# A change to a kernel

A Trainium2 kernel in Tile. Each change is traced through the code before it is run; then its result is given, and at the end why.

## The inputs

The reference program's inputs, by name, type and shape:

~~~text
x: float32 [64, 1024, 14, 14]
L0_conv_w1: float32 [256, 1024, 1, 1]
L0_conv_b1: float32 [256]
L0_conv_g1: float32 [256]
L0_conv_be1: float32 [256]
L0_conv_w2: float32 [256, 256, 3, 3]
L0_conv_b2: float32 [256]
L0_conv_g2: float32 [256]
L0_conv_be2: float32 [256]
L0_conv_w3: float32 [1024, 256, 1, 1]
L0_conv_b3: float32 [1024]
L0_conv_g3: float32 [1024]
L0_conv_be3: float32 [1024]
L0_conv_residual_scale: float32 [1]
L1_conv_w1: float32 [256, 1024, 1, 1]
L1_conv_b1: float32 [256]
L1_conv_g1: float32 [256]
L1_conv_be1: float32 [256]
L1_conv_w2: float32 [256, 256, 3, 3]
L1_conv_b2: float32 [256]
L1_conv_g2: float32 [256]
L1_conv_be2: float32 [256]
L1_conv_w3: float32 [1024, 256, 1, 1]
L1_conv_b3: float32 [1024]
L1_conv_g3: float32 [1024]
L1_conv_be3: float32 [1024]
L1_conv_residual_scale: float32 [1]
~~~

## The kernel

This version passes the check below. Parts that the changes do not touch are left out, as marked.

~~~python
import itertools
from contextlib import ExitStack
from functools import partial
import concourse.bass as bass
import concourse.tile as tile
from concourse import masks, mybir
from concourse._compat import with_exitstack
FP = mybir.dt.float32
AF = mybir.ActivationFunctionType
ALU = mybir.AluOpType
P = 128
N, C, H, W = 64, 1024, 14, 14
HW = H * W
M = 256
CS = C // P
MS = M // P
G = 2
T = N // G
PX = G * HW
WH = W // 2
EPS = 1e-5
NPX = N * HW
CH = 2
NZT = 6
FIRST, LAST = 7, 0
RUN = 3 * P
STEP = 4 * RUN
STEPS = (NPX - (FIRST + LAST) * CH * P) // STEP
LAG = 14
GI = 8
NG = N // GI
GPX = GI * HW
RT, NF = 4, 6
LINE = GI * W
BUFS = dict(ua=3, ub=3, t=2, r=4, sums=3, diffs=4, v=3, ls=3, f=2)
PARTS = 5
LAST_PARTS = 3, 4, 0
FOUR = 0, 2, 3, 4, 5
NKS = [4 if i in FOUR else 5 for i in range(NF)]
NK = max(NKS)
FSTEPS = 11
D1D2, D0, D3, D1, D2 = range(5)
SUM, DIFF, D0M2, D3M1 = range(4)
ODD, EVEN = range(2)
COLUMNS = "odd", "even"
B1, G1, BE1, B2, G2, BE2 = (MS * i for i in range(6))
B3, G3, BE3 = (6 * MS + CS * i for i in range(3))
RS = 6 * MS + 3 * CS
NPAR = RS + 1
@with_exitstack
def bottlenecks(ctx: ExitStack, tc: tile.TileContext, x, w1s, w2s, w3s, pars, out):
    nc = tc.nc
    keep = ctx.enter_context(tc.tile_pool(name="keep", bufs=1))
    small = ctx.enter_context(tc.tile_pool(name="small", bufs=2))
    dram = ctx.enter_context(tc.tile_pool(name="dram", bufs=1, space=bass.MemoryType.DRAM))
    y_all = keep.tile([P, MS, NPX], FP, tag="y", name="y")
    y_grp = y_all.rearrange("p s (g h l) -> p s g h l", g=NG, h=H)
    mids = [dram.tile([P, CS * PX], FP, tag=f"mid{t}", name=f"mid{t}") for t in range(T)]
    us = [
        [dram.tile([P, MS, MS, NKS[i], P], FP, tag=f"u{b}_{i}", name=f"u{b}_{i}") for i in range(NF)]
        for b in range(2)
    ]
    def two(t, s):
        j = t % (GI // G)
        return y_grp[:, s, t // (GI // G), :, j * G * W : (j + 1) * G * W]
    class Psum:
        def __init__(self, scope, cycle, **bufs):
            self.pool = scope.enter_context(tc.tile_pool(name="psum", bufs=1, space=bass.MemoryType.PSUM))
            self.cycle, self.bufs = itertools.cycle(cycle), bufs
        def tile(self, n=PX, tag=None):
            tag = tag or next(self.cycle)
            return self.pool.tile([P, 512], FP, tag=tag, name=tag, bufs=self.bufs.get(tag, 1))[:, :n]
    def load_x(pool, b, t, parts=1):
        xt = pool.tile([P, CS, PX], FP, tag="x", name=f"x_{b}_{t}")
        n = CS // parts
        for i in range(parts):
            nc.sync.dma_start(
                out=xt[:, i * n : (i + 1) * n, :].rearrange("p s f -> p (s f)"),
                in_=(x[t] if b == 0 else mids[t])[:, i * n * PX : (i + 1) * n * PX],
            )
        return xt
    def load_w1(pool, b, queue):
        w = pool.tile([P, MS, 2, CS // 2, P], FP, tag="w1", name=f"w1_{b}")
        n = CS // 2
        for h, o in itertools.product(range(2), range(MS)):
            step = n // 2 if b == h == o == 0 else n
            for s in range(0, n, step):
                queue.dma_start(out=w[:, o, h, s : s + step], in_=w1s[b][:, o, h, s : s + step])
        return w
    def sums_tile(pool, n):
        return pool.tile([P, n, 4 * CS // 2 * P], FP, tag="ws", name="ws")
    def combine(a, s):
        s = s.rearrange("p (i s m) -> p i s m", i=4, m=P)
        s = [s[:, i] for i in range(4)]
        tc.keep_in_program_order(nc.vector.tensor_add(s[0], a[1][0], a[1][1]))
        nc.vector.tensor_sub(s[1], s[0], a[0][0])
        tc.keep_in_program_order(nc.vector.tensor_sub(s[2], a[0][0], a[1][0]))
        nc.vector.tensor_sub(s[3], a[0][1], s[1])
        return a, s
    def combine_w1(w, s):
        return combine([[w[:, o, h] for h in range(2)] for o in range(MS)], s)
    def combine_w3(w, s):
        n = CS // 2
        return combine([[w[:, k, o * n : (o + 1) * n] for k in range(MS)] for o in range(2)], s)
    def load_w3(pool, b):
        w = pool.tile([P, MS, CS, P], FP, tag="w3", name=f"w3_{b}")
        nc.sync.dma_start(out=w, in_=w3s[b])
        return w
    def matmul(*args, **kw):
        tc.keep_in_program_order(nc.tensor.matmul(*args, **kw))
    def filters(pieces, spare):
        first, second = spare
        n, w = 4 * P, 3 * P
        def view(v, a, k):
            return v[:, a * P : (a + k) * P].rearrange("p (k m) -> p k m", m=P)
# ... lines 116 to 119 left out
        def load(piece):
            b, s, o = piece
            g = second[:, len(loads) % 2 * 3 * w :][:, : 3 * w]
            nc.sync.dma_start(out=g.rearrange("p (r m) -> p r m", r=3), in_=w2s[b][:, s, o])
            loads.append(g.rearrange("p (r k m) -> p r k m", r=3, m=P))
        def run(ins):
            tc.keep_in_program_order(ins)
        def sums(to, a, b, op):
            run(nc.vector.tensor_tensor(to, a, b, op))
        def sums_with(to, a, by, b):
            run(nc.vector.scalar_tensor_tensor(to, a, by, b, ALU.mult, ALU.add))
# ... lines 131 to 134 left out
            def scaled(v, by):
                act(v, v, AF.Copy, scale=by)
            def out(i, u, a=0):
                nc.gpsimd.dma_start(out=us[b][i][:, s, o, a : a + u.shape[1]], in_=u)
# ... lines 139 to 178 left out
    class Seven:
        def bank(self, tag):
            return self.psum.tile(self.n, self.prefix + tag)
        def p1(self):
            self.y = self.bank("y")
            yield from self.product(self.y, self.a[0][0], self.b[0][0], True)
            self.after1()
        def p2(self):
            self.x = self.bank("x")
            yield from self.product(self.x, self.a[0][1], self.b[1][0], True)
            self.after2()
        def p3(self):
            yield from self.product(self.p, self.s[3], self.b[1][1], False)
            self.after3()
        def p4(self):
            yield from self.product(self.y, self.a[1][1], self.t4, False)
            self.after4()
        def p5(self):
            self.p = self.bank("p")
            yield from self.product(self.p, self.s[0], self.t1, True)
            self.after5()
        def p6(self):
            yield from self.product(self.y, self.s[1], self.t2, False)
            self.after6()
        def p7(self):
            yield from self.product(self.y, self.s[2], self.t3, False)
            self.after7()
        def last(self):
            yield from self.p3()
            yield from self.p4()
    def stream(items, beside=lambda: None):
        before = None
# ... lines 211 to 228 left out
        before.end()
    def act(*args, **kw):
        tc.keep_in_program_order(nc.scalar.activation(*args, **kw))
    class Conv1(Seven):
        prefix = "a"
        def __init__(self, psum, pool, xs, ts, w1, par, stats):
            self.psum, self.pool, self.ts, self.par, self.stats = psum, pool, ts, par, stats
            self.a, self.s = w1
            self.n = n = len(xs) * PX // 2
            px = [slice(0, n)] * 2 if len(xs) == 2 else [slice(0, n), slice(n, 2 * n)]
            self.b = [
                [xt[:, h * CS // 2 : (h + 1) * CS // 2, p] for xt, p in zip((xs[0], xs[-1]), px)] for h in range(2)
            ]
        def sum(self, i):
            return self.pool.tile([P, CS // 2, self.n], FP, tag=f"at{i}", name=f"at{i}")
        def product(self, bank, w, b, start):
            n = CS // 2
            for i in range(n):
                matmul(bank, w[:, i, :], b[:, i, :], start=start and i == 0, stop=i == n - 1, skip_group_check=True)
                yield
        def saved(self, tag):
            v = self.pool.tile([P, self.n], FP, tag=tag, name=tag)
            act(v, self.y, AF.Copy)
            return v
        def last(self):
            yield from self.p4()
            yield from self.p3()
        def end(self):
            if self.ts[-1] == T - 1 - len(self.ts):
                summarize(self.stats, T // 2 - 1, T - len(self.ts), PX)
        def result(self, o, i, bank, more=None):
            bias = self.par[:, B1 + o : B1 + o + 1]
            if len(self.ts) == 2:
# ... lines 262 to 272 left out
        def after1(self):
            self.u1 = self.saved("au1")
            self.t1, self.t2, self.t3 = (self.sum(i) for i in range(1, 4))
            nc.vector.tensor_sub(self.t3, self.b[1][1], self.b[0][1])
            nc.vector.tensor_add(self.t2, self.t3, self.b[0][0])
            nc.vector.tensor_sub(self.t1, self.b[0][1], self.b[0][0])
        def after2(self):
            self.result(0, 0, self.x, self.u1)
        def after3(self):
            self.result(0, 1, self.p, self.u2)
        def after4(self):
            self.result(1, 0, self.y)
        def after5(self):
            pass
        def after6(self):
            self.u2 = self.saved("au2")
            self.t4 = self.sum(4)
            nc.vector.tensor_sub(self.t4, self.b[1][0], self.t2)
        def after7(self):
            self.result(1, 1, self.p, self.saved("au3"))
    def column_sums(pool, ys, n):
        sums = []
        for i in range(4):
            v = pool.tile([P, n], FP, tag=f"ct{i}", name=f"ct{i}", bufs=2 if i > 1 else 1)
            sums.append(v.rearrange("p (h l) -> p h l", l=G * W))
        t1, t2, t3, t4 = sums
        nc.vector.tensor_sub(t3, ys[1][1], ys[0][1])
        nc.vector.tensor_add(t2, t3, ys[0][0])
        nc.vector.tensor_sub(t1, ys[0][1], ys[0][0])
        nc.vector.tensor_sub(t4, ys[1][0], t2)
        return sums
    class Conv3(Seven):
        prefix = "c"
        def __init__(self, psum, pool, xt, q, n, ys, sums, w3, aff, to):
            self.psum, self.pool, self.xt, self.n = psum, pool, xt, n
            self.o, self.to = (q, q + CS // 2), to
            (a, s), (self.scale, self.shift) = w3, aff
            self.a, self.s = [[w[:, q] for w in row] for row in a], [w[:, q] for w in s]
            self.b, (self.t1, self.t2, self.t3, self.t4) = ys, sums
            self.u12 = pool.tile([P, 2 * n], FP, tag="cu12", name="cu12", bufs=2)
        def product(self, bank, w, b, start):
            matmul(
                bank.rearrange("p (h l) -> p h l", l=G * W), w, b, start=start, stop=True, skip_group_check=True
            )
            yield
        def saved(self, v, row):
            o = self.o[row]
            act(v, self.y, AF.Identity, scale=self.scale[:, o : o + 1])
            return v
        def part(self, row, i):
            return self.xt[:, self.o[row], i * self.n : (i + 1) * self.n]
        def add(self, row, i, bank):
            o, v = self.o[row], self.part(row, i)
            nc.vector.scalar_tensor_tensor(v, bank, self.scale[:, o : o + 1], v, ALU.mult, ALU.add)
        def relu(self, row):
            o = self.o[row]
            v = self.xt[:, o, :]
            act(v, v, AF.Relu, bias=self.shift[:, o : o + 1])
        def after1(self):
            self.saved(self.u12[:, : self.n], 0)
        def after6(self):
            self.saved(self.u12[:, self.n :], 0)
        def after2(self):
            self.add(0, 0, self.x)
        def after5(self):
            self.add(1, 1, self.p)
        def after7(self):
            u3 = self.saved(self.pool.tile([P, self.n], FP, tag="cu3", name="cu3", bufs=2), 1)
            nc.gpsimd.tensor_add(self.part(1, 1), self.part(1, 1), u3)
        def after3(self):
            self.add(0, 1, self.p)
            v = self.xt[:, self.o[0], :]
            nc.gpsimd.tensor_add(v, v, self.u12)
        def after4(self):
            self.add(1, 0, self.y)
        def end(self):
            for row in range(2):
                self.relu(row)
            if self.to is not None:
                nc.scalar.dma_start(out=self.to, in_=self.xt.rearrange("p s f -> p (s f)"))
    class Conv3Pair(Conv3):
        def part(self, row, i):
            return self.xt[i][:, self.o[row], :]
        def after3(self):
            self.add(0, 1, self.p)
            for i in range(2):
                v = self.part(0, i)
                nc.gpsimd.tensor_add(v, v, self.u12[:, i * self.n : (i + 1) * self.n])
        def end(self):
            for i in range(2):
                o, v = self.o[0], self.part(0, i)
                act(v, v, AF.Relu, bias=self.shift[:, o : o + 1])
        def go_out(self):
            for i in range(2):
                o, v = self.o[1], self.part(1, i)
                tc.keep_in_program_order(
                    nc.vector.tensor_scalar(v, v, self.shift[:, o : o + 1], 0.0, ALU.add, ALU.max)
                )
            q, step = self.o[0], CS // 2
            for i in range(2):
                nc.sync.dma_start(
                    out=self.to[i].rearrange("p (s f) -> p s f", s=CS)[:, q::step, :], in_=self.xt[i][:, q::step, :]
                )
    def plain_conv1(psum, t, xt, a, par, stats):
        banks = [psum.tile() for o in range(MS)]
        for h in range(2):
            for o, ps in enumerate(banks):
                for s in range(CS // 2):
                    matmul(ps, a[o][h][:, s], xt[:, h * CS // 2 + s], start=h + s == 0, stop=h + s == CS // 2)
        for o, ps in enumerate(banks):
            y = two(t, o)
            nc.scalar.activation(
                y, ps.rearrange("p (h l) -> p h l", h=H), AF.Identity, bias=par[:, B1 + o : B1 + o + 1]
            )
            nc.vector.bn_stats(stats[:, o, t, :], y)
    def norm(s, y, aff, act=nc.scalar.activation):
        scale, shift = aff
        act(y, y, AF.Relu, bias=shift[:, s : s + 1], scale=scale[:, s : s + 1])
    def norm_vector(s, y, aff, less=0.0):
        scale, shift = aff
        tc.keep_in_program_order(
            nc.vector.tensor_scalar(y, y, scale[:, s : s + 1], shift[:, s : s + 1], ALU.mult, ALU.add)
        )
        tc.keep_in_program_order(nc.vector.tensor_scalar(y, y, 0.0, less, ALU.max, ALU.add))
    def conv2(psum, pool, b, par, aff, affine_of, stats):
        order = (1, 2), (3, 4), (NF - 1, 0)
        pairs = [(g, p) for g in range(NG) for p in order]
        each = list(itertools.product(range(MS), range(MS)))
        for tag in COLUMNS * 2:
            n = MS * RT * GI * WH
            matmul(psum.tile(n, tag), ident, ident[:, :1].to_broadcast([P, n]), start=True, stop=True)
        full = RT - 1
        moments = small.tile([P, MS, 2, NG - 1], FP, tag="moments", name="moments")
        center = small.tile([P, MS], FP, tag="center", name="center")
        first_stats = pool.tile([P, MS, PARTS, nc.vector.BN_STATS_DIM], FP, tag="first_stats", name="first_stats")
        idle = pool.tile([P, GPX], FP, tag="idle", name="idle")
        def rows(g, s, k, first, end):
            return y_grp[:, s, g, 4 * first + k - 1 : 4 * end + k - 4 : 4, :]
        def new(tag, tiles=RT):
            v = pool.tile([P, MS * RT * LINE], FP, tag=tag, name=tag, bufs=BUFS.get(tag, 1))
            return v[:, : MS * tiles * LINE].rearrange("p (s r l) -> p s r l", s=MS, r=tiles)
        def last(to, g, k, by, s=slice(0, MS)):
            nc.scalar.activation(to[:, s, RT - 1, :], y_grp[:, s, g, 4 * (RT - 1) + k - 1, :], AF.Copy, scale=by)
        def stt(to, a, by, c):
            return nc.vector.scalar_tensor_tensor(to, a, by, c, ALU.mult, ALU.add)
        def combine(g, pair, before=None):
            ra, rb = (new("r", full if pair[0] == 3 else RT) for i in range(2))
            def ready(i, r):
                lines = (full if i in (3, 4) else RT) * GI
                r = r.rearrange("p s r (i w) -> p s (r i) w", i=GI)
                def half(tag):
                    return pool.tile([P, MS, RT * GI, WH], FP, tag=tag, name=tag, bufs=BUFS[tag])[:, :, :lines]
                sums, diffs = half("sums"), None
                nc.vector.tensor_add(sums, r[:, :, :, WH:], r[:, :, :, :WH])
                if i in FOUR:
                    diffs = half("diffs")
                    nc.gpsimd.tensor_sub(diffs, r[:, :, :, :WH], r[:, :, :, WH:])
                    v = pool.tile([P, MS * RT * GI * W], FP, tag="v", name="v", bufs=BUFS["v"])
                    v = v[:, : MS * lines * W].rearrange("p (s l c) -> p s l c", s=MS, c=W)
                    q = r.rearrange("p s l (q c) -> p (s l) q c", q=2)
                    nc.vector.tensor_sub(
                        v[:, :, :, 1 : W - 1].rearrange("p s l (q c) -> p (s l) q c", q=2),
                        q[:, :, :, 1:], q[:, :, :, : WH - 1],
                    )
                    nc.scalar.activation(v[:, :, :, 0], r[:, :, :, 0], AF.Copy)
                    nc.scalar.activation(v[:, :, :, W - 1], r[:, :, :, W - 1], AF.Copy, scale=-1.0)
                    r = v
                first = g == 0 and i == order[0][0]
                u = {}
                for tag, a, e in (("ub", 1, NKS[i]), ("ua", 0, 1)) if first else (("ua", 0, 1), ("ub", 1, NKS[i])):
                    n = MS * MS * (NK - 1 if a else 1) * P
                    v = pool.tile([P, n], FP, tag=tag, name=tag, bufs=BUFS[tag])
# ... lines 445 to 450 left out
                    u[a] = v
                return Products(i, lines, r, sums, diffs, u, first)
            def run(ins):
                if before is not None:
                    tc.keep_in_program_order(ins)
            both = slice(0, MS)
            if pair[0] == 1:
                t1, t2 = new("t"), new("t")
                slots = [both] if before is None else [slice(s, s + 1) for s in reversed(range(MS))]
                for part in slots:
                    if before is not None:
                        before(part.start)
                    last(t1, g, 2, -3.0, part)
                    last(t2, g, 1, -3.0, part)
                    for s in range(part.start, part.stop):
                        run(stt(t1[:, s, :full], rows(g, s, 2, 0, full), -4.0, rows(g, s, 4, 0, full)))
                        run(stt(t2[:, s, :full], rows(g, s, 1, 0, full), -4.0, rows(g, s, 3, 0, full)))
                    run(nc.vector.tensor_add(ra[:, part], t1[:, part], t2[:, part]))
                yield ready(1, ra)
                nc.vector.tensor_sub(rb, t1, t2)
                yield ready(2, rb)
            elif pair[0] == 3:
                t3, t4 = (new("t", full) for i in range(2))
                for t, k in ((t3, 4), (t4, 3)):
                    ins = nc.vector.tensor_sub(t, rows(g, both, k, 0, full), rows(g, both, k - 2, 0, full))
                    if g == 0:
                        tc.keep_in_program_order(ins)
# ... lines 478 to 481 left out
            else:
                last(ra, g, 2, -4.0)
                last(rb, g, 1, -1.0)
                for s in range(MS):
                    stt(rb[:, s, :full], rows(g, s, 3, 0, full), -5.0, rows(g, s, 5, 0, full))
                    stt(ra[:, s, :full], rows(g, s, 2, 0, full), -5.0, rows(g, s, 4, 0, full))
                for s in range(MS):
                    stt(rb[:, s, :full], rows(g, s, 1, 0, full), 4.0, rb[:, s, :full])
                yield ready(NF - 1, rb)
                for s in range(MS):
                    stt(ra[:, s, 1:], rows(g, s, 0, 1, RT), 4.0, ra[:, s, 1:])
                yield ready(0, ra)
        class Products:
            def __init__(self, i, lines, r, sums, diffs, u, first):
                self.i, self.lines, self.n = i, lines, lines * WH
                self.r, self.sums, self.diffs, self.u, self.first = r, sums, diffs, u, first
                self.four = i in FOUR
            def bank(self, tag):
                return psum.tile(MS * self.n, tag).rearrange("p (o n) -> p o n", o=MS)
            def filter(self, s, o, k):
                return self.u[1][:, s, o, k - 1] if k else self.u[0][:, s, o, 0]
            def whole(self, tag, k, v):
                to = self.bank(tag)
                for o, s in each:
                    matmul(
                        to[:, o], self.filter(s, o, k), v[:, s].rearrange("p l c -> p (l c)"),
                        start=(s == 0), stop=(s == MS - 1),
                    )
                return to
            def biased(self, to, m):
                for v in to:
                    if self.i == 1:
                        for o in range(MS):
                            nc.scalar.activation(v[:, o], m[:, o], AF.Identity, bias=par[:, B2 + o : B2 + o + 1])
                    else:
                        nc.scalar.activation(v, m, AF.Copy)
            def later(self, k, v, op):
                l = self.whole("l", k, v)
                ls = pool.tile([P, MS * RT * GI * WH], FP, tag="ls", name="ls", bufs=BUFS["ls"])
                self.ls, self.op = ls[:, : MS * self.n].rearrange("p (o n) -> p o n", o=MS), op
                self.biased([self.ls], l)
            def start(self):
                self.ls = None
                self.banks = {q: self.bank(COLUMNS[q]) for q in (EVEN, ODD)}
                if not self.first:
                    self.biased(self.banks.values(), self.whole("m", 0, self.sums))
            def middle(self):
                if self.four:
                    self.later(DIFF, self.diffs, ALU.subtract)
            def columns(self, *qs):
                r = self.r
                if self.four:
                    parts = {ODD: [(0, WH, D3M1, r[:, :, :, WH:])], EVEN: [(0, WH, D0M2, r[:, :, :, :WH])]}
                else:
                    parts = {
                        ODD: [(0, WH, D1, r[:, :, :, WH:]), (0, WH - 1, D3, r[:, :, :, WH + 1 :])],
                        EVEN: [(0, WH, D2, r[:, :, :, :WH]), (1, WH, D0, r[:, :, :, : WH - 1])],
                    }
                steps = [(q, o, part, s) for q in qs for o in range(MS) for part in parts[q] for s in range(MS)]
# ... lines 541 to 543 left out
                for q, o, (a, e, k, v), s in steps:
                    to = self.banks[q][:, o].rearrange("p (l c) -> p l c", c=WH)[:, :, a:e]
                    matmul(
                        to, self.filter(s, o, k), v[:, s], start=self.first and q not in opened, stop=True,
                        skip_group_check=True,
                    )
                    opened.add(q)
                if self.first:
                    self.later(0, self.sums, ALU.add)
            def column(self, q, v=None):
                v = self.banks[q] if v is None else v
                return v.rearrange("p o (l c) -> p (o l) c", c=WH)
            def add(self, q, to, v):
                nc.vector.tensor_tensor(to, v, self.column(q, self.ls), ALU.add if q == EVEN else self.op)
        def half(f, q):
            return f.rearrange("p o r (i q c) -> p q (o r i) c", i=GI, q=2)[:, q]
        def outputs(c):
            f = new("f", c.lines // GI)
            for q in c.banks:
                c.add(q, half(f, q), c.column(q))
            return f
        def finish():
            for g in range(NG):
                out_rows = [y_grp[:, :, g, k::4, :] for k in range(4)]
                to = {0: first_stats, NG - 1: stats[:, :, 1:]}.get(g)
                def stat(k, lines):
                    if to is first_stats or to is not None and k in LAST_PARTS:
                        for o in range(MS):
                            nc.vector.bn_stats(to[:, o, k if to is first_stats else LAST_PARTS.index(k), :], lines[:, o])
                ca = yield
                fa = None if ca.ls is None else outputs(ca)
                fb = outputs((yield))
                a, d = new("fa"), new("fb")
                if fa is not None:
                    nc.vector.tensor_add(a, fa, fb)
                    nc.vector.tensor_sub(d, fa, fb)
                else:
                    for q in ca.banks:
                        nc.vector.tensor_tensor(half(a, q), ca.column(q), half(fb, q), ALU.add)
                        nc.vector.tensor_tensor(half(d, q), ca.column(q), half(fb, q), ALU.subtract)
                fa = outputs((yield))
                fb = outputs((yield))
                c, e = new("fc", full), fa
                nc.vector.tensor_add(c, fa, fb)
                nc.vector.tensor_sub(e, fa, fb)
                a3, d3 = (v[:, :, :full] for v in (a, d))
                for o in range(MS):
                    stt(out_rows[1][:, o, :full], e[:, o], 2.0, d3[:, o])
                    stt(out_rows[2][:, o], c[:, o], 4.0, a3[:, o])
                nc.vector.tensor_add(a3, a3, c)
                stt(d3, e, 8.0, d3)
                stat(1, out_rows[1][:, :, :full])
                stat(2, out_rows[2])
                if g == NG - 1:
                    for o in range(MS):
                        lines = y_grp[:, o, g, 1 : 1 + 4 * full].rearrange("p (r k) l -> p r k l", k=4)[:, :, :2]
                        for k in range(2):
                            moment(lines, idle[:, : 2 * full * LINE].rearrange("p (r k l) -> p r k l", k=2, l=LINE), o, k, g)
                    merge()
                fa = outputs((yield))
                end = y_grp[:, :, g, H - 1]
                nc.vector.tensor_add(out_rows[3], d3, fa[:, :, :full])
                nc.vector.tensor_add(end, d[:, :, full], fa[:, :, full])
                stat(3, out_rows[3])
                stat(4, end)
                cb = yield
                if cb.ls is not None and g < NG - 1:
                    nc.vector.tensor_add(out_rows[0], a, outputs(cb))
                else:
                    if cb.ls is not None:
                        for q in cb.banks:
                            cb.add(q, half(a, q), half(a, q))
                    for q, o in itertools.product(cb.banks, range(MS)):
                        to_q, more = (
                            v[:, o].rearrange("p r (i q c) -> p q r i c", i=GI, q=2)[:, q] for v in (out_rows[0], a)
                        )
                        bank = cb.banks[q][:, o].rearrange("p (r i c) -> p r i c", r=RT, c=WH)
                        nc.vector.tensor_add(to_q, bank, more)
                stat(0, out_rows[0])
                if g == 0:
                    begin()
            yield
        def entry(eng, half, count, mean, var):
            to = stats[:, :, 0, 3 * half : 3 * half + 3]
            eng.memset(to[:, :, 0], float(count))
            eng.tensor_copy(to[:, :, 1], mean)
            eng.tensor_scalar(to[:, :, 2], var, float(count), None, ALU.mult)
        def begin():
            mv = small.tile([P, MS, nc.vector.BN_AGGR_DIM], FP, tag="mv_first", name="mv_first")
            for o in range(MS):
                nc.vector.bn_aggr(mv[:, o, :], first_stats[:, o].rearrange("p t f -> p (t f)"))
            nc.vector.tensor_scalar(center, mv[:, :, 0], -1.0, None, ALU.mult)
            entry(nc.vector, 0, GPX, mv[:, :, 0], mv[:, :, 1])
        def moment(y, to, o, k, g):
            act(
                to, y, (AF.Identity, AF.Square)[k], bias=center[:, o : o + 1], accum_out=moments[:, o, k, g - 1 : g],
            )
        def merge():
            n = GPX * (NG - 2) + 2 * full * LINE
            m = small.tile([P, MS, 2], FP, tag="m12", name="m12")
            for o in range(MS):
                nc.vector.tensor_reduce(m[:, o], moments[:, o], mybir.AxisListType.X, ALU.add)
            eng = nc.gpsimd
            eng.tensor_scalar(m, m, 1.0 / n, None, ALU.mult)
            var = small.tile([P, MS], FP, tag="m12var", name="m12var")
            eng.tensor_tensor(var, m[:, :, 0], m[:, :, 0], ALU.mult)
            eng.tensor_sub(var, m[:, :, 1], var)
            eng.tensor_sub(m[:, :, 0], m[:, :, 0], center)
            entry(eng, 1, n, m[:, :, 0], var)
        def first_norm(s):
            affine_of(s)
            top = 6
            norm(s, y_grp[:, s, 0, top:], aff)
            norm_vector(s, y_grp[:, s, 0, :top], aff)
        def items():
            for g, pair in pairs:
                yield from combine(g, pair, first_norm if (g, pair) == pairs[0] else None)
        def long_work(g, k):
            if g + 1 < NG and k in (1, 2):
                norm(k - 1, y_grp[:, k - 1, g + 1], aff, act)
                return
            i = (0, None, None, 1, 2, 3)[k] if g + 1 < NG else k
            if g > 1 and i < 4:
                o = i // 2
                moment(y_all[:, o, (g - 1) * GPX : g * GPX], idle, o, i % 2, g - 1)
        made, finished = items(), finish()
        next(finished)
        queue = [next(made) for i in range(3)]
        queue[0].start()
        for k in range(NG * NF):
            item, more = queue[0], queue[1:2]
            item.middle()
            qs = tuple(item.banks)
            if item.first:
                item.columns(*qs)
                qs = ()
            elif more and more[0].four:
                item.columns(qs[0])
                qs = qs[1:]
            for v in more:
                v.start()
            long_work(*divmod(k, NF))
            item.columns(*qs)
            finished.send(item)
            queue = queue[1:] + list(itertools.islice(made, 1))
    def conv3(psum, t, o, w3, tag=None):
        ps = psum.tile(tag=tag)
        for s in range(MS):
            matmul(
                ps.rearrange("p (h l) -> p h l", h=H), w3[:, s, o, :], two(t, s), start=(s == 0), stop=(s == MS - 1)
            )
        return ps
    def gram(psum, pool, homes, aff, minus_c, beside):
        g0, g1 = psum.tile(M + 1, "cp"), psum.tile(P + 1, "ap")
        zts = [pool.tile([P, CH, M + 1], FP, tag=f"zt{i}", name=f"zt{i}") for i in range(NZT)]
        for zt in zts:
            nc.gpsimd.memset(zt[:, :, M:], 1.0)
        zts = itertools.cycle(zts)
        head = 3 * CH * P
        start = FIRST * CH * P
        bounds = [0, CH * P, head, head + STEP, *range(2 * GPX, NPX + 1, GPX)]
        pieces = list(zip(bounds, bounds[1:]))
        def less(s, y):
            tc.keep_in_program_order(nc.vector.tensor_scalar(y, y, minus_c[:, s : s + 1], None, ALU.add))
        def norm_to(end):
            while pieces and pieces[0][0] < end:
                a, e = pieces.pop(0)
                for s in reversed(range(MS)):
                    y = y_all[:, s, a:e]
                    if a == 0 and s == 1:
                        norm_vector(s, y, aff, minus_c[:, s : s + 1])
                    else:
                        norm(s, y, aff)
                        less(s, y)
        def spread(k):
            first = start + k * STEP if k else head
            norm_to(first + STEP)
            x = homes[k % 2][:, : MS * STEP].rearrange("p (s j f) -> p s j f", s=MS, j=4)
            for i, j in itertools.product(range(4), range(4)):
                queue = nc.gpsimd if 4 * i + j in (1, 3, 6, 8, 10, 13, 15) else nc.sync
                a = first + i * RUN
                queue.dma_start(out=x[32 * i : 32 * i + 32, :, j], in_=y_all[32 * j : 32 * j + 32, :, a : a + RUN])
            return x.rearrange("p s j f -> p (s j) f")
        def by_tensor(a):
            tp = psum.tile(CH * M)
# ... lines 729 to 739 left out
        def by_vector(x, i):
            zt = next(zts)
            tc.keep_in_program_order(
                nc.vector.transpose(
                    zt[:, :, :M].rearrange("p b (n c) -> p b n c", c=32),
                    x[:, :, i * CH * 32 : (i + 1) * CH * 32].rearrange("p n (b r) -> p b n r", r=32),
                )
            )
            return zt
# ... lines 749 to 772 left out
        before = None
# ... lines 774 to 783 left out
    def conv3_stats(psum, one, grams, w3, mv, tags):
        g0p, g1p = grams
        g0 = one.tile([P, M + 1], FP, tag="g0", name="g0")
        g1 = one.tile([P, P + 1], FP, tag="g1", name="g1")
        off = one.tile([P, P], FP, tag="goff", name="goff")
# ... lines 789 to 792 left out
        quad = psum.tile(2 * CS, "ax").rearrange("p (o k) -> p o k", k=2)
        ones = one.tile([P, 1], FP, tag="ones", name="ones")
        nc.vector.memset(ones, 1.0)
        half = CS // 2
        q = one.tile([P, MS, C], FP, tag="q", name="q")
        for h in range(2):
            cols = slice(h * half, (h + 1) * half)
            t0, t1 = (psum.tile(half * P, tag) for tag in tags[2 * h : 2 * h + 2])
# ... lines 801 to 813 left out
        sq = small.tile([P, CS], FP, tag="sq", name="sq")
        nc.vector.tensor_mul(sq, mv[:, :, 0], mv[:, :, 0])
        nc.vector.tensor_sub(mv[:, :, 1], mv[:, :, 1], sq)
    def residual(psum, xt, b, t, w3, aff, made=()):
        scale, shift = aff
        to = mids[t] if b == 0 else out[t]
        step = 2 if b == 1 and t == T - 1 else CS
        for o in range(CS):
# ... lines 822 to 825 left out
            if (o + 1) % step == 0:
# ... lines 827 to 830 left out
                )
    def final(psum, pool, xpool, xs, a, w3, aff):
        units = []
        def pairs():
            for t in range(1, T - 1, 2):
                ys = [[two(t + i, s) for i in range(2)] for s in range(MS)]
                sums = column_sums(pool, ys, PX)
                for q in range(CS // 2):
                    units.append(Conv3Pair(psum, pool, xs[t : t + 2], q, PX, ys, sums, w3, aff, out[t : t + 2]))
                    yield units[-1]
                    while len(units) > 2:
                        units.pop(0).go_out()
                    if q == 1:
                        for i in range(len(xs), min(t + 5, T)):
                            xs.append(load_x(xpool, 1, i))
# ... lines 846 to 849 left out
        residual(psum, xs[T - 1], 1, T - 1, a, aff)
    def fused(psum, pool, xpool, xs, w1, w3, aff, par, stats):
        def last_convs():
            for t in range(1, T):
                if t + 1 < T:
                    xs.append(load_x(xpool, 0, t + 1))
                ys = [[two(t, s)[:, i * H // 2 : (i + 1) * H // 2] for i in range(2)] for s in range(MS)]
                n = PX // 2
                sums = column_sums(pool, ys, n)
                for q in range(CS // 2):
                    yield Conv3(psum, pool, xs[t], q, n, ys, sums, w3, aff, mids[t] if q == CS // 2 - 1 else None)
        def first_convs():
            for t in range(T):
                yield Conv1(psum, pool, xs[t : t + 1], (t,), w1, par, stats)
# ... lines 864 to 870 left out
    def stats_tile(n, name):
        return keep.tile([P, n, T, nc.vector.BN_STATS_DIM], FP, tag=f"stats{n}", name=name)
    def summarize(stats, half, end, count):
        n = stats.shape[1]
        mv = small.tile([P, n, 2, nc.vector.BN_AGGR_DIM], FP, tag=f"part{n}", name="part")
# ... lines 876 to 886 left out
    def aggregate(stats, first):
        n = stats.shape[1]
        mv = small.tile([P, n, nc.vector.BN_AGGR_DIM], FP, tag=f"mv{n}", name="mv")
        for o in range(n):
            tc.keep_in_program_order(
                nc.vector.bn_aggr(mv[:, o, :], stats[:, o, first:, :].rearrange("p t f -> p (t f)"))
            )
        return mv
    def affine(mv, par, g, be, conv_bias=None, to=None):
        n = mv.shape[1]
        def tl(name):
            return small.tile([P, n], FP, tag=f"{name}{n}", name=name)
        def run(ins):
            tc.keep_in_program_order(ins)
        v, sd, r, q, rg, minus = tl("v"), tl("sd"), tl("r"), tl("q"), tl("rg"), tl("minus")
        nc.scalar.activation(sd, mv[:, :, 1], AF.Sqrt, bias=eps)
        run(nc.vector.tensor_scalar(v, mv[:, :, 1], EPS, None, ALU.add))
        if conv_bias is None:
            off = mv[:, :, 0]
        else:
            off = tl("off")
            bias = par[:, conv_bias : conv_bias + n]
            run(nc.vector.tensor_add(off, mv[:, :, 0], bias))
            run(nc.vector.tensor_sub(off, off, bias))
        run(nc.vector.tensor_scalar(minus, off, -1.0, None, ALU.mult))
        run(nc.vector.reciprocal(r, sd))
        scale, shift = to or (tl("scale"), tl("shift"))
        run(nc.vector.tensor_mul(q, r, v))
        run(nc.vector.tensor_mul(rg, r, par[:, g : g + n]))
        run(nc.vector.scalar_tensor_tensor(q, q, -0.5, r, ALU.mult, ALU.mult))
        run(nc.vector.scalar_tensor_tensor(scale, q, 1.5, rg, ALU.add, ALU.mult))
        if n > MS:
            run(nc.vector.tensor_mul(shift, minus, scale))
            run(nc.vector.tensor_add(shift, shift, par[:, be : be + n]))
        else:
            for s in range(n):
                one = slice(s, s + 1)
                run(
                    nc.vector.scalar_tensor_tensor(
                        shift[:, one], scale[:, one], minus[:, one], par[:, be + s : be + s + 1], ALU.mult, ALU.add
                    )
                )
        return scale, shift
    def softplus(par):
        a = par[:, RS : RS + 1]
        def tl(name):
            return small.tile([P, 1], FP, tag=name, name=name)
        u, w, l, d, z = (tl(f"{name}1") for name in ("v", "sd", "r", "q", "rg"))
        nc.vector.tensor_scalar(u, a, -1.0, None, ALU.mult)
        nc.vector.tensor_tensor(u, u, a, ALU.min)
        nc.scalar.activation(u, u, AF.Exp)
# ... lines 938 to 950 left out
    ident = keep.tile([P, P], FP, tag="ident", name="ident")
    eps = keep.tile([P, 1], FP, tag="eps", name="eps")
# ... lines 953 to 955 left out
    with tc.tile_pool(name="first", bufs=1) as one, tc.tile_pool(
        name="first_x", bufs=4
    ) as xpool, ExitStack() as scope:
# ... lines 959 to 961 left out
        for b in range(2):
            p = keep.tile([P, NPAR], FP, tag=f"par{b}", name=f"par{b}")
# ... lines 964 to 967 left out
        w1 = combine_w1(w1, sums_tile(one, 1)[:, 0])
        for t, xt in enumerate(pair):
            plain_conv1(psum, t, xt, w1[0], par[0], stats1)
        spare = [y_all[:, i, NPX - CS * PX :] for i in range(MS)]
        pieces = list(itertools.product(range(2), range(MS), range(MS)))
        work = filters(pieces, spare)
        total, calls, count = FSTEPS * len(pieces), 6 * (T // 2 - 1 - CS // MS), itertools.count(1)
        def beside():
            i = next(count)
            for _ in itertools.islice(work, total * i // calls - total * (i - 1) // calls):
                pass
        def items():
            for t in range(2, T, 2):
                xs = [load_x(xpool, 0, t + i) for i in range(2)]
                yield Conv1(psum, one, xs, (t, t + 1), w1, par[0], stats1)
        for _ in stream(items(), beside):
            pass
    for b in range(2):
        pb = par[b]
        minus_c = keep.tile([P, MS], FP, tag="minus_c", name="minus_c")
        nc.vector.tensor_scalar(minus_c, pb[:, BE2 : BE2 + MS], 0.0, -1.0, ALU.max, ALU.mult)
        aff = [small.tile([P, MS], FP, tag=f"by_slot_{n}", name=n) for n in ("scale", "shift")]
        def affine_of(s):
            mv = aggregate(stats1[:, s : s + 1], T - 3 + b)
            affine(mv, pb, G1 + s, BE1 + s, to=[v[:, s : s + 1] for v in aff])
        stats2 = keep.tile([P, MS, 1 + len(LAST_PARTS), nc.vector.BN_STATS_DIM], FP, tag="stats2", name=f"stats2_{b}")
        with tc.tile_pool(name=f"conv2_{b}", bufs=1) as pool, ExitStack() as scope:
            conv2(Psum(scope, ["l"], l=2, m=2, odd=2, even=2), pool, b, pb, aff, affine_of, stats2)
        with tc.tile_pool(name=f"last_{b}", bufs=1) as one, tc.tile_pool(
            name=f"last_x_{b}", bufs=4 if b == 0 else 5
        ) as xpool:
            w3 = load_w3(one, b)
            if b == 0:
                w1 = load_w1(one, b + 1, nc.sync)
            aff = affine(aggregate(stats2, 0), pb, G2, BE2)
            with ExitStack() as scope:
                if b == 0:
                    psum = Psum(scope, ["cy", "ay", "cx", "cy", "ay"], cy=2, ay=2)
                else:
                    psum = Psum(scope, ["cy", "cx"], cy=2, cx=2, cp=2)
                with tc.tile_pool(name=f"gram_{b}", bufs=1) as pool:
                    def x_tile(name):
                        return xpool.tile([P, CS * PX], FP, tag="x", name=name)
                    ws = sums_tile(one, 2 - b)
                    homes = [x_tile("home") if b else ws.rearrange("p i n -> p (i n)"), x_tile("home")]
                    weights = []
                    def combined():
                        if b == 0:
                            weights.append(combine_w1(w1, ws[:, 1]))
                        weights.append(combine_w3(w3, ws[:, 0]))
                    beside = {FIRST + STEPS * RUN // (CH * 32): combined}
                    grams = gram(psum, pool, homes, aff, minus_c, beside)
                    made = [conv3(psum, 0, o, w3, "cx" if b else "ay") for o in range(2)]
                    mv3 = small.tile([P, CS, nc.vector.BN_AGGR_DIM], FP, tag="mv3", name="mv3")
                    conv3_stats(psum, pool, grams, w3, mv3, ("cy", "cp", "cy", "cp" if b else "cx"))
                if b == 1:
                    made += [conv3(psum, 0, o, w3, tag) for o, tag in zip(range(2, 6), ("cy", "cp") * 2)]
                aff = affine(mv3, pb, G3, BE3, conv_bias=B3)
                for a in aff:
                    nc.vector.tensor_scalar(a, a, sps[b], None, ALU.mult)
                xs = [load_x(xpool, b, t) for t in range(2 if b == 0 else 5)]
                residual(psum, xs[0], b, 0, w3, aff, made)
                with tc.tile_pool(name=f"rest_{b}", bufs=1) as pool:
                    if b == 1:
                        final(psum, pool, xpool, xs, w3, *weights, aff)
                        return
                    stats1 = stats_tile(MS, f"stats1_{b + 1}")
                    fused(psum, pool, xpool, xs, *weights, aff, par[b + 1], stats1)
def kernel(**inputs):
    import numpy as np
    import concourse.bacc as bacc
    from concourse.bass_utils import run_bass_kernel_spmd
    def packed(b):
        def get(name):
            return np.asarray(inputs[f"L{b}_conv_{name}"])
        cols = [get(n).reshape(P, MS) for n in ("b1", "g1", "be1", "b2", "g2", "be2")]
        cols += [get(n).reshape(P, CS) for n in ("b3", "g3", "be3")]
        cols.append(np.broadcast_to(get("residual_scale").reshape(1, 1), (P, 1)))
        w1 = get("w1").reshape(P, MS, P, CS).transpose(2, 3, 1, 0)
        w1 = w1.reshape(P, 2, CS // 2, MS, P).transpose(0, 3, 1, 2, 4)
        w2 = get("w2").reshape(P, MS, P, MS, 3, 3).transpose(2, 3, 4, 5, 1, 0)
        w2 = w2.transpose(0, 1, 4, 2, 3, 5).reshape(P, MS, MS, 3, 3 * P)
        w3 = get("w3").reshape(P, CS, P, MS).transpose(2, 3, 1, 0)
        return {f"w1_{b}": w1, f"w2_{b}": w2, f"w3_{b}": w3, f"par_{b}": np.concatenate(cols, axis=1)}
    x = np.asarray(inputs["x"]).reshape(T, G, P, CS, H, WH, 2)[..., ::-1].transpose(0, 2, 3, 4, 1, 6, 5)
    arrays = {"x": x.reshape(T, P, CS * PX), **packed(0), **packed(1)}
    arrays = {f"in_{k}": np.ascontiguousarray(v) for k, v in arrays.items()}
    nc = bacc.Bacc("TRN2", target_bir_lowering=False, num_devices=1)
    aps = {
        k: nc.dram_tensor(k, v.shape, mybir.dt.from_np(v.dtype), kind="ExternalInput").ap()
        for k, v in arrays.items()
    }
    out = nc.dram_tensor("out", (T, P, CS * PX), FP, kind="ExternalOutput").ap()
# ... lines 1061 to 1064 left out
    r = run_bass_kernel_spmd(nc, [arrays], core_ids=[0])
    y = r.results[0]["out"].reshape(T, P, CS, H, G, 2, WH).transpose(0, 4, 1, 2, 3, 6, 5)[..., ::-1]
    return np.ascontiguousarray(y.reshape(N, C, H, W))
~~~

## The check

Each version is built for the chip and then run in the instruction-level simulator with its race detector on. The run must end, and the outputs must be finite and agree with the reference within bounds. A version can fail by a data race, a semaphore race, a deadlock, NaN or inf, wrong values, a read of memory that it has not written, or a refusal by the build. The simulator fills memory that was never written with NaN and refuses most reads of bytes that still belong to an earlier tile. Tile gives a tile its slot at its first write; tiles of one tag take their slots in the order in which the code first writes them, while other ready work may be reordered; a deadlock over slots is found when the kernel is built.

## Change 1, to the kernel above

~~~diff
--- before.py
+++ after.py
@@ -32,9 +32,8 @@
 GPX = GI * HW
 RT, NF = 4, 6
 LINE = GI * W
-BUFS = dict(ua=3, ub=3, t=2, r=4, sums=3, diffs=4, v=3, ls=3, f=2)
-PARTS = 5
-LAST_PARTS = 3, 4, 0
+BUFS = dict(ua=3, ub=3, t=2, r=4, sums=3, diffs=4, v=3, ls=3, f=2, fa=2)
+PARTS = 4
 FOUR = 0, 2, 3, 4, 5
 NKS = [4 if i in FOUR else 5 for i in range(NF)]
 NK = max(NKS)
@@ -402,10 +401,10 @@
             n = MS * RT * GI * WH
             matmul(psum.tile(n, tag), ident, ident[:, :1].to_broadcast([P, n]), start=True, stop=True)
         full = RT - 1
-        moments = small.tile([P, MS, 2, NG - 1], FP, tag="moments", name="moments")
+        moments = small.tile([P, MS, 2, NG], FP, tag="moments", name="moments")
         center = small.tile([P, MS], FP, tag="center", name="center")
-        first_stats = pool.tile([P, MS, PARTS, nc.vector.BN_STATS_DIM], FP, tag="first_stats", name="first_stats")
-        idle = pool.tile([P, GPX], FP, tag="idle", name="idle")
+        first_stats = pool.tile([P, MS, nc.vector.BN_STATS_DIM], FP, tag="first_stats", name="first_stats")
+        idle = pool.tile([P, GPX], mybir.dt.bfloat16, tag="idle", name="idle")
         def rows(g, s, k, first, end):
             return y_grp[:, s, g, 4 * first + k - 1 : 4 * end + k - 4 : 4, :]
         def new(tag, tiles=RT):
@@ -565,11 +564,11 @@
         def finish():
             for g in range(NG):
                 out_rows = [y_grp[:, :, g, k::4, :] for k in range(4)]
-                to = {0: first_stats, NG - 1: stats[:, :, 1:]}.get(g)
+                last_group = g == NG - 1
                 def stat(k, lines):
-                    if to is first_stats or to is not None and k in LAST_PARTS:
+                    if last_group:
                         for o in range(MS):
-                            nc.vector.bn_stats(to[:, o, k if to is first_stats else LAST_PARTS.index(k), :], lines[:, o])
+                            nc.vector.bn_stats(stats[:, o, 1 + k, :], lines[o])
                 ca = yield
                 fa = None if ca.ls is None else outputs(ca)
                 fb = outputs((yield))
@@ -592,54 +591,58 @@
                     stt(out_rows[2][:, o], c[:, o], 4.0, a3[:, o])
                 nc.vector.tensor_add(a3, a3, c)
                 stt(d3, e, 8.0, d3)
-                stat(1, out_rows[1][:, :, :full])
-                stat(2, out_rows[2])
-                if g == NG - 1:
+                if g == 0:
+                    begin(out_rows[1][:, :, :full])
+                if last_group:
                     for o in range(MS):
                         lines = y_grp[:, o, g, 1 : 1 + 4 * full].rearrange("p (r k) l -> p r k l", k=4)[:, :, :2]
                         for k in range(2):
                             moment(lines, idle[:, : 2 * full * LINE].rearrange("p (r k l) -> p r k l", k=2, l=LINE), o, k, g)
-                    merge()
                 fa = outputs((yield))
                 end = y_grp[:, :, g, H - 1]
                 nc.vector.tensor_add(out_rows[3], d3, fa[:, :, :full])
                 nc.vector.tensor_add(end, d[:, :, full], fa[:, :, full])
-                stat(3, out_rows[3])
-                stat(4, end)
+                stat(0, [out_rows[3][:, o] for o in range(MS)])
+                stat(1, [end[:, o] for o in range(MS)])
+                if last_group:
+                    merge()
                 cb = yield
-                if cb.ls is not None and g < NG - 1:
-                    nc.vector.tensor_add(out_rows[0], a, outputs(cb))
-                else:
-                    if cb.ls is not None:
-                        for q in cb.banks:
-                            cb.add(q, half(a, q), half(a, q))
-                    for q, o in itertools.product(cb.banks, range(MS)):
-                        to_q, more = (
+                if last_group:
+                    for q in cb.banks:
+                        cb.add(q, half(a, q), half(a, q))
+                for j, q in enumerate(cb.banks):
+                    for o in range(MS):
+                        to, more = (
                             v[:, o].rearrange("p r (i q c) -> p q r i c", i=GI, q=2)[:, q] for v in (out_rows[0], a)
                         )
-                        bank = cb.banks[q][:, o].rearrange("p (r i c) -> p r i c", r=RT, c=WH)
-                        nc.vector.tensor_add(to_q, bank, more)
-                stat(0, out_rows[0])
-                if g == 0:
-                    begin()
+                        bank, ls = (
+                            v[:, o].rearrange("p (r i c) -> p r i c", r=RT, c=WH) for v in (cb.banks[q], cb.ls)
+                        )
+                        if last_group:
+                            nc.vector.tensor_add(to, bank, more)
+                        else:
+                            nc.vector.tensor_tensor(to, bank, ls, ALU.add if q == EVEN else cb.op)
+                    stat(2 + j, [out_rows[0][:, o].rearrange("p r (i q c) -> p q r i c", i=GI, q=2)[:, q] for o in range(MS)])
+                if not last_group:
+                    for o in range(MS):
+                        nc.gpsimd.dma_start(out=out_rows[0][:, o], in_=a[:, o], accum_op=ALU.add)
             yield
         def entry(eng, half, count, mean, var):
             to = stats[:, :, 0, 3 * half : 3 * half + 3]
             eng.memset(to[:, :, 0], float(count))
             eng.tensor_copy(to[:, :, 1], mean)
             eng.tensor_scalar(to[:, :, 2], var, float(count), None, ALU.mult)
-        def begin():
+        def begin(lines):
             mv = small.tile([P, MS, nc.vector.BN_AGGR_DIM], FP, tag="mv_first", name="mv_first")
             for o in range(MS):
-                nc.vector.bn_aggr(mv[:, o, :], first_stats[:, o].rearrange("p t f -> p (t f)"))
+                nc.vector.bn_stats(first_stats[:, o], lines[:, o])
+            for o in range(MS):
+                nc.vector.bn_aggr(mv[:, o, :], first_stats[:, o])
             nc.vector.tensor_scalar(center, mv[:, :, 0], -1.0, None, ALU.mult)
-            entry(nc.vector, 0, GPX, mv[:, :, 0], mv[:, :, 1])
         def moment(y, to, o, k, g):
-            act(
-                to, y, (AF.Identity, AF.Square)[k], bias=center[:, o : o + 1], accum_out=moments[:, o, k, g - 1 : g],
-            )
+            act(to, y, (AF.Identity, AF.Square)[k], bias=center[:, o : o + 1], accum_out=moments[:, o, k, g : g + 1])
         def merge():
-            n = GPX * (NG - 2) + 2 * full * LINE
+            n = GPX * (NG - 1) + 2 * full * LINE
             m = small.tile([P, MS, 2], FP, tag="m12", name="m12")
             for o in range(MS):
                 nc.vector.tensor_reduce(m[:, o], moments[:, o], mybir.AxisListType.X, ALU.add)
@@ -649,7 +652,11 @@
             eng.tensor_tensor(var, m[:, :, 0], m[:, :, 0], ALU.mult)
             eng.tensor_sub(var, m[:, :, 1], var)
             eng.tensor_sub(m[:, :, 0], m[:, :, 0], center)
-            entry(eng, 1, n, m[:, :, 0], var)
+            for half in range(2):
+                to = stats[:, :, 0, 3 * half : 3 * half + 3]
+                eng.memset(to[:, :, 0], n / 2)
+                eng.tensor_copy(to[:, :, 1], m[:, :, 0])
+                eng.tensor_scalar(to[:, :, 2], var, n / 2, None, ALU.mult)
         def first_norm(s):
             affine_of(s)
             top = 6
@@ -659,11 +666,13 @@
             for g, pair in pairs:
                 yield from combine(g, pair, first_norm if (g, pair) == pairs[0] else None)
         def long_work(g, k):
-            if g + 1 < NG and k in (1, 2):
-                norm(k - 1, y_grp[:, k - 1, g + 1], aff, act)
-                return
-            i = (0, None, None, 1, 2, 3)[k] if g + 1 < NG else k
-            if g > 1 and i < 4:
+            i = ("norm 0", "norm 1", 0, 1, 2, 3)[k] if g else (None, "norm 0", "norm 1", None, None, None)[k]
+            if g + 1 == NG:
+                i = (None, 0, 1, 2, 3, None)[k]
+            if i in ("norm 0", "norm 1"):
+                s = int(i[-1])
+                norm(s, y_grp[:, s, g + 1], aff, act)
+            elif i is not None:
                 o = i // 2
                 moment(y_all[:, o, (g - 1) * GPX : g * GPX], idle, o, i % 2, g - 1)
         made, finished = items(), finish()
@@ -990,7 +999,7 @@
         def affine_of(s):
             mv = aggregate(stats1[:, s : s + 1], T - 3 + b)
             affine(mv, pb, G1 + s, BE1 + s, to=[v[:, s : s + 1] for v in aff])
-        stats2 = keep.tile([P, MS, 1 + len(LAST_PARTS), nc.vector.BN_STATS_DIM], FP, tag="stats2", name=f"stats2_{b}")
+        stats2 = keep.tile([P, MS, 1 + PARTS, nc.vector.BN_STATS_DIM], FP, tag="stats2", name=f"stats2_{b}")
         with tc.tile_pool(name=f"conv2_{b}", bufs=1) as pool, ExitStack() as scope:
             conv2(Psum(scope, ["l"], l=2, m=2, odd=2, even=2), pool, b, pb, aff, affine_of, stats2)
         with tc.tile_pool(name=f"last_{b}", bufs=1) as one, tc.tile_pool(
~~~

### Trace

1. The hunks in order.
 - Constants: `fa=2` is added to `BUFS`, `PARTS` becomes 4 and `LAST_PARTS` goes.
 - `conv2` tiles: `moments` gets NG columns, `first_stats` becomes [P, MS, 6], and `idle` becomes bf16.
 - `finish`: `to` gives way to `last_group`, and `stat` writes `stats[:, o, 1 + k, :]` in the last group only.
 - `finish`, middle and end: `begin` moves to the fourth product, `merge` to after the fifth. Row 0 is written straight from the banks, and `a` is added by a GpSimd DMA with `accum_op`.
 - `begin`, `moment`, `merge`: one `bn_stats` per slot, column `g`, and both halves of entry 0 written in `merge`.
 - `long_work`: a new table of norms and moments.
 - `stats2`: third dimension `1 + PARTS` = 5.

2. Space in the conv2 scope, bytes per partition. ua 3×2048 = 6144 and ub 3×8192 = 24576. t 7168, r 14336, sums 5376, diffs 7168, v 10752, ls 5376 and f 7168. fa 2×3584 = 7168, fb 3584, fc 3584, idle 1568×2 = 3136 and first_stats 64. The sum is 105600. In `keep`, y is 2×12544×4 = 100352, the `stats2` tag 1536, ident 512, the pars 320, eps and minus_c 64: 102784. The tags printed for `small` come to about 2.5 KB over two buffers. The total is near 210900, against 224−16 = about 208 KiB. Tiles in omitted lines are not counted. Against the passing version the change is fa +3584, idle −3136, first_stats −192, which is +256. `moments` goes from 112 to 128 bytes, the same after padding to 32. About 2 KB remains, so the growth fits on the printed figures.

3. Does the larger `stats2` tile cost anything, or meet another tile? `stats_tile(MS, ...)` uses the tag `stats{n}`, also "stats2", at 2×32×6×4 = 1536 bytes, while the new tile is 240. The slot keeps its size. The first write of the new tile is now in group 7, later than before. The last reads of stats1 are in `affine_of`, at the first item. The slot is free by then.

4. Shapes in `finish`. H = 14, so `k::4` gives rows 0,4,8,12 for k=0, rows 3,7,11 for k=3, and `end` is row 13. `out_rows[0][:, o]` is [128, 4, 112], with a row step of 448 elements. `a[:, o]` is [128, 4, 112]. The DMA operands agree, and each destination element is named once.

5. Row 0 for g = 0..6. The old value is `a + (bank ± ls)`. The new lines write `bank`, `ls` with `ALU.add if q == EVEN else cb.op`, then the DMA adds `a`. `cb` is item i = 0, in `FOUR`, so `middle` has set `ls` and `op` = subtract. Its lines are 32 and n = 224 = 4·8·7, so `"p (r i c)"` with r=4, c=7 gives i=8. Each tensor_tensor has one PSUM input (the bank) and one SBUF input (`ls`), which is legal for VectorE. The halves q = 1 and q = 0 cover the whole row. The value is unchanged.

6. Row 0 for g = 7. `cb.add(q, half(a, q), half(a, q))` gives a ± ls, then bank + more. That is the old branch for this group. No DMA follows.

7. Is the accumulate ordered with its neighbours? It reads and writes `y` and reads `a`. The VectorE writes of `to` and the last write of `a` (`tensor_add(a3, a3, c)`) precede it in the code, and dependencies are tracked per tile access, so the DMA waits for them. The Trainium skill warns that nothing holds the bytes of an accumulate against another access. The next access of group g's row 0 is `moment` in group g+1, k = 2..5, traced after the send and therefore waiting on the DMA's completion. The two DMAs, o = 0 and 1, touch different bytes. Group g+1's VectorE writes are at another `g` index. No unordered pair appears.

8. Is the DMA legal? The Trainium skill puts accumulation on the GpSimd queue only, and this is `nc.gpsimd.dma_start`. Both sides are fp32 in SBUF, so there is no cast. Partitions come from dim 0 and the last dim is a contiguous 448-byte run, 4 runs per partition. The skill states no bar on an SBUF source with an SBUF destination. Whether the builder adds one is not shown; this stays a small risk.

9. Slots of `fa`. Group 0 takes slot 0, group 1 slot 1, and group 2 waits for group 0's DMA. That DMA depends on VectorE work of group 0, which is earlier in the code. The GpSimd queue also carries `diffs` subtractions for later items, none of which the DMA needs beyond those already traced. No wait points forward, so no cycle is found.

10. Walk of `long_work`. At g = 0, k=1,2 norm group 1, whose first item (index 6) is made at the end of k=3: in time. At g = 3, k=0,1 norm group 4 and k=2..5 give moments i=0..3 of group 2 into column 2. At g = 6, group 7 is normed and column 5 is filled. At g = 7, k=1..4 fill column 6. `finish` at its fourth product of group 7 writes column 7 for both slots and both kinds. All eight columns are written, and each group 1..7 is normed once.

11. Does `merge` run before the last moment is traced? It follows the send of k=4. `long_work(7, 4)`, i=3, is called before that send, and column 7 comes from the send at k=3. Both precede `merge`.

12. Counts. Group 7's moments cover rows 1,2,5,6,9,10 = 672 = `2 * full * LINE`. n = 1568·7 + 672 = 11648, half 5824. Statistics entries: rows 3,7,11 = 336, row 13 = 112, two halves of row 0 = 224 each, total 896. 896 + 672 = 1568 = GPX. Each element of the batch is counted once. Two halves of equal mean, each with M2 = var·n/2, aggregate to mean and variance of n. Entries 0..4 are all written before `aggregate(stats2, 0)`.

13. Is `center` ready, and good enough? `begin` at g=0 runs after the write `stt(out_rows[1][:, o, :full], ...)`, and the first moment is at g=1, k=2. It is a shift estimated from 336 values. `merge` subtracts it from the mean and removes its effect from the variance exactly, so only rounding depends on it.

14. Does bf16 `idle` spoil the sums? The accumulator adds the fp32 results and goes to `moments`, still fp32. Nothing reads `idle`. A low-precision check of the builder would have to look at the discarded output; the printed code cannot settle that.

15. The new `bn_stats` input is [128, 4, 8, 7], steps 448, 14, 1: three free dims where earlier calls had at most two. The Trainium skill gives an operand as a 4-D layout of step and count pairs, so it can be encoded. 224 elements is below the 336 of another call. Whether the builder narrows `bn_stats` is a residual doubt.

16. Names. The change rebinds `half` only inside `merge`; `finish` still sees the function. `to` in `finish` is no longer read by `stat`. `entry` is unused. No printed line still uses `LAST_PARTS`.

17. Weighing. No value, ordering or coverage fault was found. The riskiest new access is the accumulating DMA into `out_rows[0]`. It is closed by the tracked dependencies on both sides. What remains is refusal of the DMA form, the three-dim `bn_stats` or the bf16 discard output. The forecast is a pass.

Verdict before the run: it passes the check (chance of passing: 82 in 100).

### Result

The version passed the check. It also gave the right result on a Trainium2 chip.

## Why change 1 passed

A near version read memory that it had not written, or went out of bounds:

~~~text
RuntimeError: Attempt to read data for sbuf tensor moments_1348 (id: 168) accessed memory that's partially uninitialized
~~~

From that version to this one:

~~~diff
--- before.py
+++ after.py
@@ -599,5 +599,4 @@
                         for k in range(2):
                             moment(lines, idle[:, : 2 * full * LINE].rearrange("p (r k l) -> p r k l", k=2, l=LINE), o, k, g)
-                    merge()
                 fa = outputs((yield))
                 end = y_grp[:, :, g, H - 1]
@@ -606,4 +605,6 @@
                 stat(0, [out_rows[3][:, o] for o in range(MS)])
                 stat(1, [end[:, o] for o in range(MS)])
+                if last_group:
+                    merge()
                 cb = yield
                 if last_group:
~~~

The version holds because `merge()` runs only when every column of `moments` has been written. The easiest place to break this was the last group.

`long_work` with `g + 1 == NG` uses `(None, 0, 1, 2, 3, None)[k]`, so the moments of group 6 come at k = 1 to 4. The last one (`o` = 1, kind 1, column 6) is traced by `long_work(7, 4)`. The send that follows it, at k = 4, resumes `finish` at the fifth product. There `if last_group: merge()` now stands after the two `stat` calls. Column 7 was filled one send earlier.

In the near version `merge()` stood directly behind the column 7 moments, so it ran on the send of k = 3. `tensor_reduce(m[:, o], moments[:, o], ...)` then read column 6 for `o` = 1, kind 1, before any instruction wrote it. The message names the tensor `moments_1348` and says "partially uninitialized"; the exact element follows from the code.

The passing kernel before the change called `merge()` at the earlier place safely, since its last-group table `i = k` ended the moments at k = 3, before that send.

The rule comes from the code and the message: Tile follows accesses in traced order, so a read traced before its write gets no dependency on it.

The trace in hindsight. The forecast was right. Step 11 decided it: it places `long_work(7, 4)` before the send that reaches `merge()`, the very order the near version broke. Step 17 nevertheless ranked the accumulating DMA as the riskiest access.

Step 7 is false in one detail: "The next access of group g's row 0 is `moment` in group g+1, k = 2..5". For g = 6 the moments come at k = 1 to 4. The ordering still holds, since they are traced after the DMA.

The pass settles the doubts left open in steps 2, 8, 14 and 15: the space fits, and the builder accepts the accumulating SBUF-to-SBUF DMA, the bf16 discard output and the three-dimensional `bn_stats` input. The chip run also gave the right result.

To carry over. When a schedule table for producers is shifted by a step and a generator consumes their results, list the last producer's step and the send that resumes the consumer. Check that every column is written in traced order before the reduction.
